# Two-layer graph attention block, then a top-two mixture of experts

A Trainium2 kernel in raw Bass, and a series of changes to it. Each change is traced through the code, then its result is given.

Each engine runs its own instruction stream in one `nc.Block`, and named semaphores order the streams against each other. For four batches of 256 rows, Vector finds each row's largest value, which `onehot` marks, and Tensor, Scalar and Vector carry the selected context through two feature layers with an ELU each, adding the gated result to `x_sb` as `xa`. Vector's statistics and Pool's power then normalise `xa`, and a 32-step expert loop pipelines `pe_up`, the Silu, `pe_pick`, the weighing and `pe_down` with fixed lags. Many float32 operands are split into a rounded `_hi` part and a `_lo` remainder, and PSUM banks and SBUF slots are reused under semaphore counts. A check computed by Vector, Scalar and Pool sets a flag that guards a `general` path with the full softmax.

## The inputs

The reference program's inputs, by name, type and shape:

~~~text
x: float32 [4, 256, 256]
ctx_512: float32 [4, 256, 64]
g_xattn: float32 [1]
g_ffn: float32 [1]
L0_xattn_W0: float32 [8, 64, 32]
L0_xattn_a_self0: float32 [8, 32]
L0_xattn_a_neigh0: float32 [8, 32]
L0_xattn_b0: float32 [8, 32]
L0_xattn_W1: float32 [8, 256, 32]
L0_xattn_a_self1: float32 [8, 32]
L0_xattn_a_neigh1: float32 [8, 32]
L0_xattn_b1: float32 [8, 32]
L0_ffn_Wg1: float32 [8, 256]
L0_ffn_Wg2: float32 [8, 8]
L0_ffn_Wup: float32 [8, 128, 256]
L0_ffn_bup: float32 [8, 128]
L0_ffn_Wdown: float32 [8, 256, 128]
L0_ffn_bdown: float32 [8, 256]
~~~

## The kernel

This version passes the check below. Parts that the changes do not touch are left out, as marked.

~~~python
from contextlib import ExitStack
import numpy as np
import concourse.bass as bass
from concourse import mybir
ALU = mybir.AluOpType
ACT = mybir.ActivationFunctionType
AX = mybir.AxisListType
F32 = mybir.dt.float32
F32R = mybir.dt.float32r
BF16 = mybir.dt.bfloat16
I32 = mybir.dt.int32
U32 = mybir.dt.uint32
P = 128
B, N, D = 4, 256, 256
FIN = 64
H, FO = 8, 32
E, HE = 8, 128
T = B * N
NT = T // P
C = N // P
STEPS = B * E
PICK_LAG = 8
DOWN_LAG = PICK_LAG + 2
SILU_SLOTS = PICK_LAG + 1
HID_SLOTS = 3
WQ = 4
EQ = E // WQ
EPS = 1e-5
MASK = 1e10
LRELU = 0.2
PK_W0, PK_B0, PK_GATE, PK_BUP, PK_WG1, PK_WG2 = 0, 256, 258, 260, 268, 284
PK = PK_WG2 + E * E
def build(nc, x, ctx_in, ctx_t, small, w1, bias_2, b0_r, b1_r, wup, wdown, bdown_2, check_w, avec, out):
    with ExitStack() as stack:
        def sb(name, shape, dt=F32):
            return stack.enter_context(nc.sbuf_tensor(name, shape, dt))
        def sem(name):
            return stack.enter_context(nc.semaphore(name))
# ... lines 39 to 117 left out
        def slots(t):
            flat = t.rearrange("p b c n -> p (b c n)") if len(t.shape) == 4 else t.rearrange("p a b -> p (a b)")
            return [flat[:, k * C * N:(k + 1) * C * N].rearrange("p (c n) -> p c n", c=C) for k in range(4)]
        gz, gexp, pr, alpha_t = slots(elu_exp[:])
        sc, sc2, alpha, gh = slots(h1[:])
        feat, fprod, gh_t, spare_slot = slots(out_sb[:])
        mask, a01_bc, a23_bc, b_bc = slots(xn[:])
# ... lines 125 to 136 left out
        bank = stack.enter_context(nc.psum_tensor("bank", [P, 8, 512], F32))
        TURN, ONCE, TWICE, FEAT0, FEAT1 = (2, 0, 2, 0), 4, 5, (6, 7, 6, 7), (1, 3, 6, 7)
        XT, ROUTE, UP, PICK, DOWN = 0, 2, (4, 5), (1, 3), (6, 7)
        x_in = [sem(f"x_in{b}") for b in range(B)]
        ctx_ld, small_ld, w1_ld, bias_ld, wup_ld, wdown_ld, bdown_ld, check_ld = (
            sem(n) for n in ("ctx_ld", "small_ld", "w1_ld", "bias_ld", "wup_ld", "wdown_ld", "bdown_ld", "check_ld"))
        raw_zero, ident_bf_rdy, ident_rdy, pick_raw, pick_rdy, consts_rdy, ones_r_rdy, gates_rdy, bias_zero = (
            sem(n) for n in ("raw_zero", "ident_bf_rdy", "ident_rdy", "pick_raw", "pick_rdy", "consts_rdy", "ones_r_rdy",
                             "gates_rdy", "bias_zero"))
        ctx_hi_rdy, ctx_lo_rdy, w0_hi_rdy, w0_lo_rdy, w1_hi_rdy, w1_lo_rdy, wup_hi_rdy, wup_lo_rdy = (
            sem(n) for n in ("ctx_hi_rdy", "ctx_lo_rdy", "w0_hi_rdy", "w0_lo_rdy", "w1_hi_rdy", "w1_lo_rdy", "wup_hi_rdy",
                             "wup_lo_rdy"))
        wdown_hi_rdy, wdown_lo_rdy, bdown_hi_rdy, bdown_lo_rdy, wg1_hi_rdy, wg1_lo_rdy, bias_hi_rdy, bias_rdy = (
            sem(n) for n in ("wdown_hi_rdy", "wdown_lo_rdy", "bdown_hi_rdy", "bdown_lo_rdy", "wg1_hi_rdy", "wg1_lo_rdy",
                             "bias_hi_rdy", "bias_rdy"))
        top_rdy, onehot_rdy, turn_mm, onehot_t_rdy, once_mm, once_rdy, twice_mm, twice_rdy = (
            sem(n) for n in ("top_rdy", "onehot_rdy", "turn_mm", "onehot_t_rdy", "once_mm", "once_rdy", "twice_mm",
                             "twice_rdy"))
        feat0_mm, neg0_rdy, exp0_rdy, h1_rdy, h1_hi_rdy, h1_lo_rdy, h1_lo2_rdy = (
            sem(n) for n in ("feat0_mm", "neg0_rdy", "exp0_rdy", "h1_rdy", "h1_hi_rdy", "h1_lo_rdy", "h1_lo2_rdy"))
        feat1_mm, neg1_rdy, exp1_rdy, elu1_rdy, xa_rdy = (
            sem(n) for n in ("feat1_mm", "neg1_rdy", "exp1_rdy", "elu1_rdy", "xa_rdy"))
        peaks_part, peaks_rdy, peaks_all_rdy, check_step, xsq_rdy, flag_step, good_rdy, flag_rdy = (
            sem(n) for n in ("peaks_part", "peaks_rdy", "peaks_all_rdy", "check_step", "xsq_rdy", "flag_step", "good_rdy",
                             "flag_rdy"))
        stat_rdy, mv_rdy, veps_rdy, rstd_rdy, xn_rdy, xt_mm, xt_hi_rdy, xt_lo_rdy = (
            sem(n) for n in ("stat_rdy", "mv_rdy", "veps_rdy", "rstd_rdy", "xn_rdy", "xt_mm", "xt_hi_rdy", "xt_lo_rdy"))
        gate_mm, gate_in_rdy, gate_h_rdy, logit_step, ldiff_rdy, lidx_rdy, lth_rdy, score_step, score_rdy, score_mm, score_t_rdy = (
            sem(n) for n in ("gate_mm", "gate_in_rdy", "gate_h_rdy", "logit_step", "ldiff_rdy", "lidx_rdy", "lth_rdy",
                             "score_step", "score_rdy", "score_mm", "score_t_rdy"))
        up_mm, pick_mm, silu_rdy, hid_rdy, hid_hi_rdy, hid_lo_rdy, down_mm, out_rdy, stored = (
            sem(n) for n in ("up_mm", "pick_mm", "silu_rdy", "hid_rdy", "hid_hi_rdy", "hid_lo_rdy", "down_mm", "out_rdy",
                             "stored"))
        g_bc_ld, g_graph_ld, g_stat, g_mv, g_vec, g_sqrt, g_feat_mm, g_feat, g_diag, g_row_mm, g_max, g_exp = (
            sem(n) for n in ("g_bc_ld", "g_graph_ld", "g_stat", "g_mv", "g_vec", "g_sqrt", "g_feat_mm", "g_feat", "g_diag",
                             "g_row_mm", "g_max", "g_exp"))
        g_alpha, g_alpha_mm, g_alpha_t, g_out_mm, g_z, g_neg, g_zexp, g_h, g_h_mm, g_h_t, g_xa = (
            sem(n) for n in ("g_alpha", "g_alpha_mm", "g_alpha_t", "g_out_mm", "g_z", "g_neg", "g_zexp", "g_h", "g_h_mm",
                             "g_h_t", "g_xa"))
        block = stack.enter_context(nc.Block())
        VEC_HEAD = 5
        VEC_LAYER = 4 + H * VEC_HEAD
        VEC_GRAPH = 6 + 2 * VEC_LAYER
        LOGIT_STEPS = 2 + C
        SCORE_STEPS = 9
        def pair(b):
            return slice(C * b, C * b + C)
# ... lines 184 to 198 left out
        def _(sp):
# ... lines 200 to 220 left out
            def general():
                sp.dma_start(b_bc[:, 0, :], b0_r.broadcast_to([P, H * FO])).then_inc(g_bc_ld, 16)
                sp.dma_start(b_bc[:, 1, :], b1_r.broadcast_to([P, H * FO])).then_inc(g_bc_ld, 16)
                for k in range(4):
                    sp.dma_start(a_bc[k][:, 0, :], avec[k].rearrange("h o -> (h o)").rearrange("(a n) -> a n", a=1)
                                 .broadcast_to([P, H * FO])).then_inc(g_bc_ld, 16)
                with sp.Fori(0, B) as b:
                    sp.wait_ge(g_xa, b + 1)
                    sp.dma_start(ctxt_b, ctx_t[:, bass.ds(b * N, N)]).then_inc(g_graph_ld, 16)
                store(1)
            on_general(sp, general)
        def row_power(pool, run, b):
            nb = run * B + b
            pool.wait_ge(mv_rdy, (nb + 1) * C)
            nc.gpsimd.tensor_scalar(veps[:, pair(b)], mv[:, pair(b), 1], EPS, None, ALU.add).then_inc(veps_rdy, 1)
            pool.wait_ge(veps_rdy, nb + 1)
            nc.gpsimd.tensor_tensor(rstd[:, pair(b)], veps[:, pair(b)], powers[:, 0:C], ALU.pow).then_inc(rstd_rdy, 1)
        def scores(pool, run, b):
            nb = run * B + b
            r = pair(b)
            done = [nb * SCORE_STEPS]
            def link(ins, chained=True):
                done[0] += 1
                ins.then_inc(score_step, 1)
                if chained:
                    pool.wait_ge(score_step, done[0])
            pool.wait_ge(lidx_rdy, C * (nb + 1))
            link(nc.gpsimd.tensor_copy(lidx_f[:, r, 0:2], lidx[:, r, 0:2]))
            pool.wait_ge(lth_rdy, nb + 1)
            link(nc.gpsimd.tensor_scalar(prob[:, 0, r], lth[:, r], 0.5, 0.5, ALU.mult, ALU.add), False)
            link(nc.gpsimd.tensor_scalar(prob[:, 1, r], lth[:, r], -0.5, 0.5, ALU.mult, ALU.add))
            for k in range(2):
                for t in range(C * b, C * b + C):
                    link(nc.gpsimd.tensor_scalar(hit[:, k, t, :], expert_no[:], lidx_f[:, t, k:k + 1], prob[:, k, t:t + 1],
                                                 ALU.is_equal, ALU.mult), k == 1 and t == C * b + C - 1)
            link(nc.gpsimd.tensor_tensor(score[:, r, :], hit[:, 0, r, :], hit[:, 1, r, :], ALU.add))
            link(nc.gpsimd.tensor_copy(score_hi[:, r, :], score[:, r, :]))
            if run >= 1:
                pool.wait_ge(score_mm, run * B)
            nc.gpsimd.tensor_copy(score_parts[:, r, 0:E], score_hi[:, r, :].bitcast(F32)).then_inc(score_rdy, 1)
            nc.gpsimd.tensor_tensor(score_parts[:, r, E:2 * E], score[:, r, :], score_hi[:, r, :].bitcast(F32),
                                    ALU.subtract).then_inc(score_rdy, 1)
            assert done[0] == (nb + 1) * SCORE_STEPS
        @block.gpsimd
        def _(pool):
# ... lines 266 to 288 left out
            pool.wait_ge(w1_hi_rdy, 1)
            nc.gpsimd.tensor_tensor(w1_lo[:], w1_sb[:], w1_hi[:].bitcast(F32), ALU.subtract).then_inc(w1_lo_rdy, 1)
            def wup_part(q):
                cols, _ = quarter(q)
                pool.wait_ge(wup_hi_rdy, q + 1)
                nc.gpsimd.tensor_tensor(wup_lo[:, :, cols], wup_sb[:, :, cols], wup_hi[:, :, cols].bitcast(F32),
                                        ALU.subtract).then_inc(wup_lo_rdy, 1)
            def wdown_part(q):
                _, es = quarter(q)
                pool.wait_ge(wdown_hi_rdy, q + 1)
                nc.gpsimd.tensor_tensor(wdown_lo[:, es, :], wdown_sb[:, es, :], wdown_hi[:, es, :].bitcast(F32),
                                        ALU.subtract).then_inc(wdown_lo_rdy, 1)
            wup_part(0)
            wup_part(1)
            row_power(pool, 0, 0)
            pool.wait_ge(h1_hi_rdy, 3)
            nc.gpsimd.tensor_tensor(h1_lo[:, 2, :, :], h1[:, 2, :, :], h1_hi[:, 2, :, :].bitcast(F32),
                                    ALU.subtract).then_inc(h1_lo2_rdy, 1)
            wup_part(2)
            row_power(pool, 0, 1)
            wup_part(3)
            scores(pool, 0, 0)
            row_power(pool, 0, 2)
            wdown_part(0)
            wdown_part(1)
            row_power(pool, 0, 3)
            wdown_part(2)
            wdown_part(3)
            scores(pool, 0, 1)
            done = [0]
            def link(ins):
                done[0] += 1
                ins.then_inc(check_step, 1)
                pool.wait_ge(check_step, done[0])
            def tt(o, a, b, op):
                link(nc.gpsimd.tensor_tensor(o, a, b, op))
            def ts(o, a, *rest):
                link(nc.gpsimd.tensor_scalar(o, a, *rest))
# ... lines 327 to 342 left out
            def check_rows():
                pool.wait_ge(xsq_rdy, NT)
                ts(rms[:], xsq[:], 1.0 / D, EPS, ALU.mult, ALU.add)
                tt(rms[:], rms[:], powers[:, NT:2 * NT], ALU.pow)
                tt(lead[:], top[:, :, 0], top[:, :, 1], ALU.subtract)
                ts(size[:], top[:, :, 0], -1.0, 0.0, ALU.mult, ALU.max)
                ts(good[:], top[:, :, 0], 0.0, None, ALU.max)
# ... lines 350 to 353 left out
                tt(need[:], need[:], size[:], ALU.add)
                tt(lead[:], lead[:], need[:], ALU.subtract)
                ts(good[:], lead[:], 0.0, None, ALU.is_gt)
                nc.gpsimd.partition_all_reduce(good_all[:], good[:], P, bass.bass_isa.ReduceOp.add).then_inc(good_rdy, 1)
# ... lines 358 to 361 left out
            def general():
                for b in range(B):
                    row_power(pool, 1, b)
                for b in range(B):
                    scores(pool, 1, b)
            on_general(pool, general)
        def act_xt(act, run, b):
            act.wait_ge(xt_mm, run * B + b + 1)
            nc.scalar.copy(xt_hi[:, b, :, :], both(XT)).then_inc(xt_hi_rdy, 1)
        def act_gate(act, run, b):
            act.wait_ge(gate_in_rdy, run * B + b + 1)
            nc.scalar.activation(gate_h[:, pair(b), :], gate_in[:, pair(b), :], ACT.Tanh).then_inc(gate_h_rdy, 1)
        def act_diff(act, run, b):
            act.wait_ge(ldiff_rdy, run * B + b + 1)
            nc.scalar.activation(lth[:, pair(b)], ldiff[:, pair(b)], ACT.Tanh, scale=0.5).then_inc(lth_rdy, 1)
        def act_silu(act, run, k):
            n = run * STEPS + k
            act.wait_ge(up_mm, n + 1)
            if n >= SILU_SLOTS:
                act.wait_ge(hid_rdy, n - SILU_SLOTS + 1)
            nc.scalar.activation(act_out[:, n % SILU_SLOTS, :], bank[:, UP[n % 2], 0:N], ACT.Silu,
                                 bias=bup_sb[:, k % E:k % E + 1]).then_inc(silu_rdy, 1)
        def act_hid(act, run, k):
            n = run * STEPS + k
            act.wait_ge(hid_rdy, n + 1)
            if n >= HID_SLOTS:
                act.wait_ge(down_mm, n - HID_SLOTS + 1)
            nc.scalar.copy(hid_hi[:, n % HID_SLOTS, :], hid[:, n % 2, :]).then_inc(hid_hi_rdy, 1)
        def act_experts(act, run, extra):
            for i in range(STEPS + PICK_LAG):
                b, e = i // E, i % E
                if i < STEPS:
                    act_silu(act, run, i)
                    if b >= 1 and e == 1:
                        act_gate(act, run, b)
                    if e == 1 + min(b, 1):
                        act_diff(act, run, b)
                for step in extra.get(i, ()):
                    step()
                if i >= PICK_LAG:
                    act_hid(act, run, i - PICK_LAG)
                if e == 4 and b + 1 < B:
                    act_xt(act, run, b + 1)
                if run == 0 and 12 <= i < 12 + NT:
                    t = i - 12
                    nc.scalar.activation(out_sq(t), x_sb[:, t, :], ACT.Square, accum_out=xsq[:, t:t + 1]).then_inc(xsq_rdy, 1)
        def out_sq(t):
            return h1[:, t // 2, t % 2, :]
        @block.scalar
        def _(act):
# ... lines 412 to 415 left out
            def turned(b):
                act.wait_ge(turn_mm, b + 1)
                nc.scalar.copy(onehot_t[:, b, :, :], turned_bank(b)).then_inc(onehot_t_rdy, 1)
            def once_copy(b):
                act.wait_ge(once_mm, b + 1)
                nc.scalar.copy(once[:, b, :, :], bank[:, ONCE, 0:N].rearrange("p (c n) -> p c n", c=C)).then_inc(once_rdy, 1)
            def twice_copy(b):
                act.wait_ge(twice_mm, b + 1)
                nc.scalar.copy(twice[:, b, :], bank[:, TWICE, 0:N]).then_inc(twice_rdy, 1)
            def exp0(b):
                act.wait_ge(feat0_mm, b + 1)
                nc.scalar.activation(elu_exp[:, b, :, :], both(FEAT0[b]), ACT.Relu, scale=-1.0).then_inc(neg0_rdy, 1)
                act.wait_ge(neg0_rdy, b + 1)
                nc.scalar.activation(elu_exp[:, b, :, :], elu_exp[:, b, :, :], ACT.Exp, scale=-1.0).then_inc(exp0_rdy, 1)
            def h1_part(b):
                act.wait_ge(h1_rdy, b + 1)
                nc.scalar.copy(h1_hi[:, b, :, :], h1[:, b, :, :]).then_inc(h1_hi_rdy, 1)
            def exp1(b):
                act.wait_ge(feat1_mm, b + 1)
                nc.scalar.activation(elu_exp[:, b, :, :], both(FEAT1[b]), ACT.Relu, scale=-1.0).then_inc(neg1_rdy, 1)
                act.wait_ge(neg1_rdy, b + 1)
                nc.scalar.activation(elu_exp[:, b, :, :], elu_exp[:, b, :, :], ACT.Exp, scale=-1.0).then_inc(exp1_rdy, 1)
            def wup_part(q):
                cols, _ = quarter(q)
                act.wait_ge(wup_ld, 16)
                nc.scalar.copy(wup_hi[:, :, cols], wup_sb[:, :, cols]).then_inc(wup_hi_rdy, 1)
            def wdown_part(q):
                _, es = quarter(q)
                act.wait_ge(wdown_ld, 16)
                nc.scalar.copy(wdown_hi[:, es, :], wdown_sb[:, es, :]).then_inc(wdown_hi_rdy, 1)
# ... lines 446 to 453 left out
            nc.scalar.activation(gates[:], small_sb[:, PK_GATE:PK_BUP], ACT.Tanh).then_inc(gates_rdy, 1)
            turned(2)
            once_copy(1)
            act.wait_ge(w1_ld, 16)
            nc.scalar.copy(w1_hi[:], w1_sb[:]).then_inc(w1_hi_rdy, 1)
            exp0(0)
            twice_copy(1)
            once_copy(2)
            turned(3)
            h1_part(0)
            exp0(1)
            twice_copy(2)
            once_copy(3)
            wup_part(0)
            h1_part(1)
            wup_part(1)
            exp1(0)
            twice_copy(3)
            exp0(2)
            exp1(1)
            h1_part(2)
            exp0(3)
            wup_part(2)
            h1_part(3)
            exp1(2)
            act_xt(act, 0, 0)
            wup_part(3)
            wdown_part(0)
            exp1(3)
            act_gate(act, 0, 0)
            act_experts(act, 0, {2: [lambda: wdown_part(1)], 4: [lambda: wdown_part(2)], 6: [lambda: wdown_part(3)]})
            def general():
                with act.Fori(0, B) as b:
                    act.wait_ge(g_vec, b * VEC_GRAPH + 1)
                    nc.scalar.activation(grstd[:], gve[:], ACT.Sqrt).then_inc(g_sqrt, 1)
                    for l in range(2):
                        act.wait_ge(g_feat_mm, b * 2 + (l + 1))
                        nc.scalar.copy(feat, bank[:, 0, :]).then_inc(g_feat, 1)
                        with act.Fori(0, H) as h:
                            turn = b * (2 * H) + h + (l * H + 1)
                            act.wait_ge(g_max, turn)
                            for c in range(C):
                                nc.scalar.activation(pr[:, c, :], sc2[:, c, :], ACT.Exp, bias=nmax[:, c:c + 1],
                                                     accum_out=psum_p[:, c:c + 1]).then_inc(g_exp, 1)
                            act.wait_ge(g_alpha_mm, turn)
                            nc.scalar.copy(alpha_t, bank[:, 2, :]).then_inc(g_alpha_t, 1)
                        act.wait_ge(g_z, b * 2 + (l + 1))
                        nc.scalar.activation(gneg, gz, ACT.Relu, scale=-1.0).then_inc(g_neg, 1)
                        act.wait_ge(g_neg, b * 2 + (l + 1))
                        nc.scalar.activation(gexp, gneg, ACT.Exp, scale=-1.0).then_inc(g_zexp, 1)
                        if l == 0:
                            act.wait_ge(g_h_mm, b + 1)
                            nc.scalar.copy(gh_t, bank[:, 4, :]).then_inc(g_h_t, 1)
                act_xt(act, 1, 0)
                act_gate(act, 1, 0)
                act_experts(act, 1, {})
            on_general(act, general)
        def pe_xt(pe, run, b):
            nb = run * B + b
            if nb == 0:
                pe.wait_ge(ident_rdy, 1)
            else:
                pe.wait_ge(xt_lo_rdy, nb)
            pe.wait_ge(xn_rdy, C * (nb + 1))
            for c in range(C):
                for t in range(C):
                    mm = nc.tensor.transpose(both(XT)[:, c, t * P:(t + 1) * P], xn[:, C * b + t, c * P:(c + 1) * P], ident[:])
            mm.then_inc(xt_mm, 1)
        def pe_gate(pe, run, b):
            nb = run * B + b
            if nb == 0:
                pe.wait_ge(wg1_lo_rdy, 1)
            else:
                pe.wait_ge(score_t_rdy, nb)
            pe.wait_ge(xt_lo_rdy, nb + 1)
# ... lines 529 to 535 left out
        def pe_score(pe, run, b):
            pe.wait_ge(score_rdy, 2 * (run * B + b + 1))
            for t in range(C):
                mm = nc.tensor.transpose(bank[0:2 * E, ROUTE, t * P:(t + 1) * P], score_parts[:, C * b + t, :], ident[:])
            mm.then_inc(score_mm, 1)
        def pe_up(pe, run, k):
# ... lines 542 to 544 left out
            if n >= 2:
                pe.wait_ge(silu_rdy, n - 1)
            if n < E and n % EQ == 0:
                pe.wait_ge(wup_lo_rdy, n // EQ + 1)
            dst = bank[:, UP[n % 2], 0:N]
# ... lines 550 to 566 left out
        def pe_down(pe, run, k):
# ... lines 568 to 570 left out
            if n == 0:
                pe.wait_ge(bdown_lo_rdy, 1)
            if n < E and n % EQ == 0:
                pe.wait_ge(wdown_lo_rdy, n // EQ + 1)
            if e == 0 and nb < 2:
                pe.wait_ge(elu1_rdy, 3 + nb)
            if e == 0 and nb >= 2:
                pe.wait_ge(out_rdy, (nb - 1) * C)
            pe.wait_ge(hid_hi_rdy, n + 1)
# ... lines 580 to 591 left out
        def pe_experts(pe, run):
            for i in range(STEPS + DOWN_LAG):
                b, e = i // E, i % E
                if i < STEPS:
                    pe_up(pe, run, i)
                if PICK_LAG <= i < STEPS + PICK_LAG:
                    pe_pick(pe, run, i - PICK_LAG)
                if i >= DOWN_LAG:
                    pe_down(pe, run, i - DOWN_LAG)
                if e == 4 and b + 1 < B:
                    pe_xt(pe, run, b + 1)
                if e == 5 and b < B:
                    pe_score(pe, run, b)
                if e == 7 and b + 1 < B:
                    pe_gate(pe, run, b + 1)
        @block.tensor
        def _(pe):
            def turn(b):
                if b == 0:
                    pe.wait_ge(ident_bf_rdy, 1)
                if b >= 2:
# ... lines 613 to 619 left out
            def once_part(b):
                if b == 0:
                    pe.wait_ge(ctx_lo_rdy, 1)
                else:
                    pe.wait_ge(once_rdy, b)
                pe.wait_ge(onehot_t_rdy, b + 1)
# ... lines 626 to 638 left out
            def feat0(b):
# ... lines 640 to 643 left out
                if b >= 2:
                    pe.wait_ge(h1_rdy, b - 1)
                pe.wait_ge(twice_rdy, b + 1)
                for c in range(C):
                    dst = bank[:, FEAT0[b], c * N:(c + 1) * N]
                    nc.tensor.matmul(dst, bias_parts[:, 0, c * P:(c + 1) * P], ones_r[:], start=True, stop=False)
                    nc.tensor.matmul(dst, w0_hi[:, c * P:(c + 1) * P], twice[:, b, :], start=False, stop=False)
                    mm = nc.tensor.matmul(dst, w0_lo[:, c * P:(c + 1) * P], twice[:, b, :], start=False, stop=True)
                mm.then_inc(feat0_mm, 1)
            def feat1(b):
                if b == 0:
                    pe.wait_ge(w1_lo_rdy, 1)
                if b == 2:
                    pe.wait_ge(h1_lo2_rdy, 1)
                else:
                    pe.wait_ge(h1_lo_rdy, b + 1 - b // 3)
                for t in range(C):
                    dst = bank[:, FEAT1[b], t * D:(t + 1) * D]
                    nc.tensor.matmul(dst, ones_r[:, 0:P], bias_parts[:, 1, :], start=True, stop=False)
                    for c in range(C):
                        rows = slice(t * P, (t + 1) * P)
                        nc.tensor.matmul(dst, h1_hi[:, b, c, rows], w1_hi[:, c, :], start=False, stop=False)
                        nc.tensor.matmul(dst, h1_hi[:, b, c, rows], w1_lo[:, c, :], start=False, stop=False)
                        mm = nc.tensor.matmul(dst, h1_lo[:, b, c, rows], w1_hi[:, c, :], start=False, stop=(c == C - 1))
                mm.then_inc(feat1_mm, 1)
            turn(0)
# ... lines 670 to 691 left out
            def general():
                with pe.Fori(0, B) as b:
                    for l in range(2):
                        if l == 0:
                            pe.wait_ge(g_graph_ld, b * 16 + 16)
                        else:
                            pe.wait_ge(g_h_t, b + 1)
                        for j in range(C):
                            dst = bank[:, 0, j * D:(j + 1) * D]
                            if l == 0:
                                mm = nc.tensor.matmul(dst, ctxt_b[:, j * P:(j + 1) * P], w0_sb[0:FIN, :], start=True, stop=True)
                            else:
                                for c in range(C):
                                    mm = nc.tensor.matmul(dst, gh_t[:, c, j * P:(j + 1) * P], w1_sb[:, c, :],
                                                          start=(c == 0), stop=(c == C - 1))
                        mm.then_inc(g_feat_mm, 1)
                        with pe.Fori(0, H) as h:
                            turn = b * (2 * H) + h + (l * H + 1)
                            pe.wait_ge(g_diag, turn)
                            for j in range(C):
                                mm = nc.tensor.matmul(bank[:, 1, j * P:(j + 1) * P], ones[:], diag[:, j, :],
                                                      start=True, stop=True)
                            mm.then_inc(g_row_mm, 1)
                            pe.wait_ge(g_alpha, turn * 2)
                            for i in range(C):
                                for j in range(C):
                                    mm = nc.tensor.transpose(bank[:, 2, j * N + i * P:j * N + (i + 1) * P],
                                                             alpha[:, i, j * P:(j + 1) * P], ident[:])
                            mm.then_inc(g_alpha_mm, 1)
                            pe.wait_ge(g_alpha_t, turn)
                            for i in range(C):
                                for j in range(C):
                                    mm = nc.tensor.matmul(bank[:, 3, bass.ds(h * FO + i * D, FO)],
                                                          alpha_t[:, j, i * P:(i + 1) * P],
                                                          feat[:, j, bass.ds(h * FO, FO)],
                                                          start=(j == 0), stop=(j == C - 1))
                            mm.then_inc(g_out_mm, 1)
                        if l == 0:
                            pe.wait_ge(g_h, b * 2 + 1)
                            for i in range(C):
                                for c in range(C):
                                    mm = nc.tensor.transpose(bank[:, 4, c * N + i * P:c * N + (i + 1) * P],
                                                             gh[:, i, c * P:(c + 1) * P], ident[:])
                            mm.then_inc(g_h_mm, 1)
                pe_xt(pe, 1, 0)
                pe_gate(pe, 1, 0)
                pe_experts(pe, 1)
            on_general(pe, general)
        def dve_stats(dve, run, b):
            for t in range(C * b, C * b + C):
                nc.vector.bn_stats(stat[:, t, :], xa[:, t, :]).then_inc(stat_rdy, 1)
            for t in range(C * b, C * b + C):
                dve.wait_ge(stat_rdy, NT * run + t + 1)
                nc.vector.bn_aggr(mv[:, t, :], stat[:, t, :]).then_inc(mv_rdy, 1)
        def dve_norm(dve, run, b):
            dve.wait_ge(rstd_rdy, run * B + b + 1)
            for t in range(C * b, C * b + C):
                nc.vector.tensor_scalar(xn[:, t, :], xa[:, t, :], mv[:, t, 0:1], rstd[:, t:t + 1],
                                        ALU.subtract, ALU.mult).then_inc(xn_rdy, 1)
        def dve_xt(dve, run, b):
            dve.wait_ge(xt_hi_rdy, run * B + b + 1)
            nc.vector.tensor_tensor(xt_lo[:, b, :, :], both(XT), xt_hi[:, b, :, :].bitcast(F32), ALU.subtract).then_inc(xt_lo_rdy, 1)
        def dve_gate_sum(dve, run, b):
            dve.wait_ge(gate_mm, run * B + b + 1)
            nc.vector.tensor_reduce(gate_in[:, pair(b), :],
                                    bank[:, ROUTE, 0:C * 2 * E].rearrange("p (t k e) -> p t e k", t=C, k=2),
                                    AX.X, ALU.add).then_inc(gate_in_rdy, 1)
        def dve_logits(dve, run, b):
            nb = run * B + b
            r = pair(b)
            done = [nb * LOGIT_STEPS]
            def link(ins, chained=True):
                done[0] += 1
                ins.then_inc(logit_step, 1)
                if chained:
                    dve.wait_ge(logit_step, done[0])
            dve.wait_ge(gate_h_rdy, nb + 1)
            link(nc.vector.tensor_tensor(gate_prod[:],
                                         gate_h[:, r, :].rearrange("p t (a k) -> p t a k", a=1).broadcast_to([P, C, E, E]),
                                         wg2_sb.rearrange("p (a e) k -> p a e k", a=1).broadcast_to([P, C, E, E]), ALU.mult))
            link(nc.vector.tensor_reduce(logits[:, r, :], gate_prod[:], AX.X, ALU.add))
            for t in range(C * b, C * b + C):
                link(nc.vector.max(ltop[:, t, :], logits[:, t, :]), t == C * b + C - 1)
            nc.vector.tensor_tensor(ldiff[:, r], ltop[:, r, 0], ltop[:, r, 1], ALU.subtract).then_inc(ldiff_rdy, 1)
            for t in range(C * b, C * b + C):
                nc.vector.max_index(lidx[:, t, :], ltop[:, t, :], logits[:, t, :]).then_inc(lidx_rdy, 1)
            assert done[0] == (nb + 1) * LOGIT_STEPS
        def dve_scores(dve, run, b):
            dve.wait_ge(score_mm, run * B + b + 1)
            nc.vector.tensor_copy(score_t[:, b, :], bank[0:2 * E, ROUTE, 0:N]).then_inc(score_t_rdy, 1)
# ... lines 782 to 790 left out
        def dve_weigh_lo(dve, run, k):
# ... lines 792 to 795 left out
            nc.vector.tensor_tensor(hid_lo[:, n % HID_SLOTS, :], hid[:, n % 2, :], hid_hi[:, n % HID_SLOTS, :].bitcast(F32),
                                    ALU.subtract).then_inc(hid_lo_rdy, 1)
        def dve_finish(dve, run, b):
            dve.wait_ge(down_mm, (run * B + b + 1) * E)
            if run == 1 and b == 0:
                dve.wait_ge(stored, 16 * B)
            for t in range(C):
                nc.vector.scalar_tensor_tensor(out=out_sb[:, C * b + t, :], in0=bank[:, DOWN[b % 2], t * D:(t + 1) * D],
                                               scalar=gates[:, 1:2], in1=xa[:, C * b + t, :],
                                               op0=ALU.mult, op1=ALU.add).then_inc(out_rdy, 1)
        def dve_experts(dve, run, extra):
            for i in range(STEPS + PICK_LAG + 1):
                b, e = i // E, i % E
                if e == 0 and 1 <= b < B:
                    dve_gate_sum(dve, run, b)
                if PICK_LAG <= i < STEPS + PICK_LAG:
                    dve_weigh(dve, run, i - PICK_LAG)
                if i > PICK_LAG:
                    dve_weigh_lo(dve, run, i - PICK_LAG - 1)
                if e == 1 and 1 <= b < B:
                    dve_logits(dve, run, b)
                for step in extra.get(i, ()):
                    step()
                if e == 3 and b >= 2:
                    dve_finish(dve, run, b - 2)
                if e == 5 and b + 1 < B:
                    dve_xt(dve, run, b + 1)
                if e == 6 and b < B:
                    dve_scores(dve, run, b)
                if e == 7 and b + 2 < B:
                    dve_norm(dve, run, b + 2)
            dve_finish(dve, run, B - 1)
        @block.vector
        def _(dve):
            nc.vector.memset(bias_sb[:], 0.0).then_inc(bias_zero, 1)
            nc.vector.memset(ones_r[:].bitcast(F32), 1.0).then_inc(ones_r_rdy, 1)
            nc.vector.memset(peaks[:], 0.0).then_inc(peaks_part, 1)
            def rows_top(b):
                dve.wait_ge(x_in[b], 16)
                for t in range(C * b, C * b + C):
                    nc.vector.max(top[:, t, :], x_sb[:, t, :]).then_inc(top_rdy, 1)
                for t in range(C * b, C * b + C if b < B - 1 else C * b):
                    dve.wait_ge(top_rdy, t + 1)
                    nc.vector.tensor_scalar(onehot[:, t, :], x_sb[:, t, :], top[:, t, 0:1], None,
                                            ALU.is_equal).then_inc(onehot_rdy, 1)
            def elu0(b):
                dve.wait_ge(exp0_rdy, b + 1)
                nc.vector.scalar_tensor_tensor(out=h1[:, b, :, :], in0=elu_exp[:, b, :, :], scalar=-1.0,
                                               in1=both(FEAT0[b]), op0=ALU.add, op1=ALU.max).then_inc(h1_rdy, 1)
            def elu0_lo(b):
                dve.wait_ge(h1_hi_rdy, b + 1)
                nc.vector.tensor_tensor(h1_lo[:, b, :, :], h1[:, b, :, :], h1_hi[:, b, :, :].bitcast(F32),
                                        ALU.subtract).then_inc(h1_lo_rdy, 1)
            def elu1(b):
                dve.wait_ge(exp1_rdy, b + 1)
                nc.vector.scalar_tensor_tensor(out=elu_exp[:, b, :, :], in0=elu_exp[:, b, :, :], scalar=-1.0,
                                               in1=both(FEAT1[b]), op0=ALU.add, op1=ALU.max).then_inc(elu1_rdy, 1)
            def gated(b):
                dve.wait_ge(elu1_rdy, b + 1)
                if b == 0:
                    dve.wait_ge(gates_rdy, 1)
                nc.vector.scalar_tensor_tensor(out=xa[:, pair(b), :], in0=elu_exp[:, b, :, :], scalar=gates[:, 0:1],
                                               in1=x_sb[:, pair(b), :], op0=ALU.mult, op1=ALU.add).then_inc(xa_rdy, 1)
            def stats(b):
                dve.wait_ge(xa_rdy, b + 1)
                dve_stats(dve, 0, b)
            rows_top(0)
            dve.wait_ge(ctx_hi_rdy, 1)
            nc.vector.tensor_tensor(ctx_parts[:, :, FIN:2 * FIN], ctx_sb[:], ctx_parts[:, :, 0:FIN].bitcast(F32),
                                    ALU.subtract).then_inc(ctx_lo_rdy, 1)
            rows_top(1)
            dve.wait_ge(small_ld, 16)
            dve.wait_ge(w0_hi_rdy, 1)
            nc.vector.tensor_tensor(w0_lo[:], w0_sb, w0_hi[:].bitcast(F32), ALU.subtract).then_inc(w0_lo_rdy, 1)
            rows_top(2)
            dve.wait_ge(bias_hi_rdy, 1)
            nc.vector.tensor_tensor(bias_parts[32:33, :, :], bias_sb[32:33, :, :], bias_parts[32:33, :, :].bitcast(F32),
                                    ALU.subtract).then_inc(bias_rdy, 1)
            rows_top(3)
            nc.vector.tensor_copy(wg1_parts[:, :, 0:E], wg1_sb).then_inc(wg1_hi_rdy, 1)
            dve.wait_ge(wg1_hi_rdy, 1)
            nc.vector.tensor_tensor(wg1_parts[:, :, E:2 * E], wg1_sb, wg1_parts[:, :, 0:E].bitcast(F32),
                                    ALU.subtract).then_inc(wg1_lo_rdy, 1)
            dve.wait_ge(pick_raw, 2)
            nc.vector.tensor_copy(pick[:], pick_f).then_inc(pick_rdy, 1)
            elu0(0)
            elu0_lo(0)
            elu0(1)
            dve.wait_ge(bdown_ld, 16)
            nc.vector.tensor_copy(bdown_hi[:], bdown_sb[:]).then_inc(bdown_hi_rdy, 1)
            elu0_lo(1)
            dve.wait_ge(bdown_hi_rdy, 1)
            nc.vector.tensor_tensor(bdown_lo[:], bdown_sb[:], bdown_hi[:].bitcast(F32), ALU.subtract).then_inc(bdown_lo_rdy, 1)
            elu1(0)
            gated(0)
            elu0(2)
            stats(0)
            elu1(1)
            dve_norm(dve, 0, 0)
            elu0(3)
            gated(1)
            elu0_lo(3)
            dve_xt(dve, 0, 0)
            elu1(2)
            stats(1)
            dve_gate_sum(dve, 0, 0)
            gated(2)
            elu1(3)
            dve_logits(dve, 0, 0)
            dve_norm(dve, 0, 1)
            def check_peaks():
                w0t = check_sb[:, 0:C * FIN].rearrange("p (c k) -> p c k", c=C)
                w1t = check_sb[:, C * FIN:].rearrange("p (c k) -> p c k", c=C)
                dve.wait_ge(check_ld, 32)
                dve.wait_ge(peaks_part, 1)
                nc.vector.tensor_reduce(peaks[:, 0:1], ctx_sb[:], AX.XY, ALU.max, apply_absolute_value=True).then_inc(peaks_part, 1)
                nc.vector.tensor_reduce(colsum[:, 0:2], w0t, AX.X, ALU.add, apply_absolute_value=True).then_inc(peaks_part, 1)
                nc.vector.tensor_reduce(colsum[:, 2:4], w1t, AX.X, ALU.add, apply_absolute_value=True).then_inc(peaks_part, 1)
                nc.vector.tensor_reduce(peaks[0:H, 3:7], a_sb[:], AX.X, ALU.add, apply_absolute_value=True).then_inc(peaks_part, 1)
                nc.vector.tensor_reduce(peaks[:, 7:8], b0_sb, AX.X, ALU.max, apply_absolute_value=True).then_inc(peaks_part, 1)
                dve.wait_ge(peaks_part, 6)
                nc.vector.tensor_reduce(peaks[:, 1:3], colsum[:].rearrange("p (k c) -> p k c", c=2), AX.X, ALU.max
                                        ).then_inc(peaks_rdy, 1)
            def check_flag():
                dve.wait_ge(good_rdy, 1)
                nc.vector.tensor_reduce(flag_f[:], good_all[:], AX.X, ALU.min).then_inc(flag_step, 1)
                dve.wait_ge(flag_step, 1)
                nc.vector.tensor_scalar(flag_f[:], flag_f[:], float(P), None, ALU.is_lt).then_inc(flag_step, 1)
                dve.wait_ge(flag_step, 2)
                nc.vector.tensor_copy(flag[:], flag_f[:]).then_inc(flag_rdy, 1)
            dve_experts(dve, 0, {0: [lambda: stats(2)], 1: [lambda: gated(3)], 2: [lambda: stats(3)], 11: [check_peaks],
                                 STEPS: [check_flag]})
            def general():
                nc.vector.memset(nmax[:], 0.0).then_inc(g_xa, 1)
                for t in range(NT):
                    nc.vector.bn_stats(xstat[:, t, :], x_sb[:, t, :]).then_inc(g_stat, 1)
                for t in range(NT):
                    dve.wait_ge(g_stat, t + 1)
                    nc.vector.bn_aggr(xmv[:, t, :], xstat[:, t, :]).then_inc(g_mv, 1)
                dve.wait_ge(g_mv, NT)
                with dve.Fori(0, B) as b:
                    def link(ins, base):
                        ins.then_inc(g_vec, 1)
                        dve.wait_ge(g_vec, base)
# ... lines 940 to 943 left out
                    for c in range(C):
                        rows = x_sb[:, bass.ds(b * C + c, 1), :].rearrange("p a n -> p (a n)")
                        link(nc.vector.tensor_scalar(mask[:, c, :], rows, xmv[:, bass.ds(b * C + c, 1), 0],
                                                     grstd[:, c:c + 1], ALU.subtract, ALU.mult), g0 + (3 + c))
                    link(nc.vector.tensor_scalar(mask, mask, -1.0, 1.0, ALU.mult, ALU.add), g0 + 5)
                    link(nc.vector.tensor_scalar(mask, mask, -MASK, None, ALU.mult), g0 + 6)
# ... lines 950 to 1000 left out
_OUT = ("out", (B, N, D))
def kernel(x, ctx_512, g_xattn, g_ffn, L0_xattn_W0, L0_xattn_a_self0, L0_xattn_a_neigh0, L0_xattn_b0, L0_xattn_W1,
# ... lines 1003 to 1006 left out
    def a(v):
        return np.asarray(v)
    def by_partition(v):
        return v.reshape(-1, P, v.shape[-1]).transpose(1, 0, 2).reshape(P, -1)
# ... lines 1011 to 1040 left out
    for name, v in arrays.items():
        feed[f"in_{name}"] = np.ascontiguousarray(v)
        args.append(nc.dram_tensor(f"in_{name}", v.shape, mybir.dt.from_np(v.dtype), kind="ExternalInput").ap())
    args.append(nc.dram_tensor(_OUT[0], _OUT[1], F32, kind="ExternalOutput").ap())
# ... lines 1045 to 1052 left out
~~~

## The check

Each version is built for the chip and then run in the instruction-level simulator with its race detector on. The run must end, and the outputs must be finite and agree with the reference within bounds. A version can fail by a data race (a PSUM bank conflict among them), a semaphore race, a deadlock, NaN or inf, wrong values, a read of memory that it has not written, or a refusal by the build. The simulator fills memory that was never written with NaN and refuses most reads of bytes that still belong to an earlier tile.

## Change 1, to the kernel above

This one passes the check and is taken as given; a later change starts from it.

~~~diff
--- before.py
+++ after.py
@@ -152,8 +152,8 @@
         top_rdy, onehot_rdy, turn_mm, onehot_t_rdy, once_mm, once_rdy, twice_mm, twice_rdy = (
             sem(n) for n in ("top_rdy", "onehot_rdy", "turn_mm", "onehot_t_rdy", "once_mm", "once_rdy", "twice_mm",
                              "twice_rdy"))
-        feat0_mm, neg0_rdy, exp0_rdy, h1_rdy, h1_hi_rdy, h1_lo_rdy, h1_lo2_rdy = (
-            sem(n) for n in ("feat0_mm", "neg0_rdy", "exp0_rdy", "h1_rdy", "h1_hi_rdy", "h1_lo_rdy", "h1_lo2_rdy"))
+        feat0_mm, neg0_rdy, exp0_rdy, h1_rdy, h1_hi_rdy, h1_lo_rdy = (
+            sem(n) for n in ("feat0_mm", "neg0_rdy", "exp0_rdy", "h1_rdy", "h1_hi_rdy", "h1_lo_rdy"))
         feat1_mm, neg1_rdy, exp1_rdy, elu1_rdy, xa_rdy = (
             sem(n) for n in ("feat1_mm", "neg1_rdy", "exp1_rdy", "elu1_rdy", "xa_rdy"))
         peaks_part, peaks_rdy, peaks_all_rdy, check_step, xsq_rdy, flag_step, good_rdy, flag_rdy = (
@@ -301,19 +301,16 @@
             wup_part(0)
             wup_part(1)
             row_power(pool, 0, 0)
-            pool.wait_ge(h1_hi_rdy, 3)
-            nc.gpsimd.tensor_tensor(h1_lo[:, 2, :, :], h1[:, 2, :, :], h1_hi[:, 2, :, :].bitcast(F32),
-                                    ALU.subtract).then_inc(h1_lo2_rdy, 1)
             wup_part(2)
+            wup_part(3)
             row_power(pool, 0, 1)
-            wup_part(3)
+            wdown_part(0)
             scores(pool, 0, 0)
+            wdown_part(1)
             row_power(pool, 0, 2)
-            wdown_part(0)
-            wdown_part(1)
-            row_power(pool, 0, 3)
             wdown_part(2)
             wdown_part(3)
+            row_power(pool, 0, 3)
             scores(pool, 0, 1)
             done = [0]
             def link(ins):
@@ -387,17 +384,15 @@
             if n >= HID_SLOTS:
                 act.wait_ge(down_mm, n - HID_SLOTS + 1)
             nc.scalar.copy(hid_hi[:, n % HID_SLOTS, :], hid[:, n % 2, :]).then_inc(hid_hi_rdy, 1)
-        def act_experts(act, run, extra):
+        def act_experts(act, run):
             for i in range(STEPS + PICK_LAG):
                 b, e = i // E, i % E
                 if i < STEPS:
                     act_silu(act, run, i)
                     if b >= 1 and e == 1:
                         act_gate(act, run, b)
-                    if e == 1 + min(b, 1):
+                    if b >= 1 and e == 2:
                         act_diff(act, run, b)
-                for step in extra.get(i, ()):
-                    step()
                 if i >= PICK_LAG:
                     act_hid(act, run, i - PICK_LAG)
                 if e == 4 and b + 1 < B:
@@ -460,28 +455,32 @@
             twice_copy(1)
             once_copy(2)
             turned(3)
+            wup_part(0)
             h1_part(0)
             exp0(1)
             twice_copy(2)
             once_copy(3)
-            wup_part(0)
+            wup_part(1)
             h1_part(1)
-            wup_part(1)
             exp1(0)
             twice_copy(3)
             exp0(2)
+            wup_part(2)
             exp1(1)
             h1_part(2)
             exp0(3)
-            wup_part(2)
+            wup_part(3)
+            wdown_part(0)
             h1_part(3)
             exp1(2)
             act_xt(act, 0, 0)
-            wup_part(3)
-            wdown_part(0)
+            wdown_part(1)
             exp1(3)
             act_gate(act, 0, 0)
-            act_experts(act, 0, {2: [lambda: wdown_part(1)], 4: [lambda: wdown_part(2)], 6: [lambda: wdown_part(3)]})
+            wdown_part(2)
+            act_diff(act, 0, 0)
+            wdown_part(3)
+            act_experts(act, 0)
             def general():
                 with act.Fori(0, B) as b:
                     act.wait_ge(g_vec, b * VEC_GRAPH + 1)
@@ -506,7 +505,8 @@
                             nc.scalar.copy(gh_t, bank[:, 4, :]).then_inc(g_h_t, 1)
                 act_xt(act, 1, 0)
                 act_gate(act, 1, 0)
-                act_experts(act, 1, {})
+                act_diff(act, 1, 0)
+                act_experts(act, 1)
             on_general(act, general)
         def pe_xt(pe, run, b):
             nb = run * B + b
@@ -600,7 +600,7 @@
                     pe_down(pe, run, i - DOWN_LAG)
                 if e == 4 and b + 1 < B:
                     pe_xt(pe, run, b + 1)
-                if e == 5 and b < B:
+                if e == 6 and b < B:
                     pe_score(pe, run, b)
                 if e == 7 and b + 1 < B:
                     pe_gate(pe, run, b + 1)
@@ -653,10 +653,7 @@
             def feat1(b):
                 if b == 0:
                     pe.wait_ge(w1_lo_rdy, 1)
-                if b == 2:
-                    pe.wait_ge(h1_lo2_rdy, 1)
-                else:
-                    pe.wait_ge(h1_lo_rdy, b + 1 - b // 3)
+                pe.wait_ge(h1_lo_rdy, b + 1)
                 for t in range(C):
                     dst = bank[:, FEAT1[b], t * D:(t + 1) * D]
                     nc.tensor.matmul(dst, ones_r[:, 0:P], bias_parts[:, 1, :], start=True, stop=False)
@@ -820,10 +817,10 @@
                     dve_finish(dve, run, b - 2)
                 if e == 5 and b + 1 < B:
                     dve_xt(dve, run, b + 1)
-                if e == 6 and b < B:
+                if e == 6 and b + 2 < B:
+                    dve_norm(dve, run, b + 2)
+                if e == 7 and b < B:
                     dve_scores(dve, run, b)
-                if e == 7 and b + 2 < B:
-                    dve_norm(dve, run, b + 2)
             dve_finish(dve, run, B - 1)
         @block.vector
         def _(dve):
@@ -867,10 +864,10 @@
             dve.wait_ge(small_ld, 16)
             dve.wait_ge(w0_hi_rdy, 1)
             nc.vector.tensor_tensor(w0_lo[:], w0_sb, w0_hi[:].bitcast(F32), ALU.subtract).then_inc(w0_lo_rdy, 1)
-            rows_top(2)
             dve.wait_ge(bias_hi_rdy, 1)
             nc.vector.tensor_tensor(bias_parts[32:33, :, :], bias_sb[32:33, :, :], bias_parts[32:33, :, :].bitcast(F32),
                                     ALU.subtract).then_inc(bias_rdy, 1)
+            rows_top(2)
             rows_top(3)
             nc.vector.tensor_copy(wg1_parts[:, :, 0:E], wg1_sb).then_inc(wg1_hi_rdy, 1)
             dve.wait_ge(wg1_hi_rdy, 1)
@@ -891,6 +888,7 @@
             elu0(2)
             stats(0)
             elu1(1)
+            elu0_lo(2)
             dve_norm(dve, 0, 0)
             elu0(3)
             gated(1)
~~~

## Change 2, on top of change 1

~~~diff
--- before.py
+++ after.py
@@ -893,14 +893,14 @@
             elu0(3)
             gated(1)
             elu0_lo(3)
+            stats(1)
+            elu1(2)
             dve_xt(dve, 0, 0)
-            elu1(2)
-            stats(1)
+            gated(2)
+            dve_norm(dve, 0, 1)
             dve_gate_sum(dve, 0, 0)
-            gated(2)
             elu1(3)
             dve_logits(dve, 0, 0)
-            dve_norm(dve, 0, 1)
             def check_peaks():
                 w0t = check_sb[:, 0:C * FIN].rearrange("p (c k) -> p c k", c=C)
                 w1t = check_sb[:, C * FIN:].rearrange("p (c k) -> p c k", c=C)
@@ -921,7 +921,7 @@
                 nc.vector.tensor_scalar(flag_f[:], flag_f[:], float(P), None, ALU.is_lt).then_inc(flag_step, 1)
                 dve.wait_ge(flag_step, 2)
                 nc.vector.tensor_copy(flag[:], flag_f[:]).then_inc(flag_rdy, 1)
-            dve_experts(dve, 0, {0: [lambda: stats(2)], 1: [lambda: gated(3)], 2: [lambda: stats(3)], 11: [check_peaks],
+            dve_experts(dve, 0, {0: [lambda: stats(2)], 1: [lambda: gated(3)], 2: [lambda: stats(3)], 20: [check_peaks],
                                  STEPS: [check_flag]})
             def general():
                 nc.vector.memset(nmax[:], 0.0).then_inc(g_xa, 1)
~~~

The change reorders Vector's calls between `elu0_lo(3)` and `dve_logits(dve, 0, 0)`, putting `stats(1)`, `elu1(2)` and `dve_norm(dve, 0, 1)` earlier, and moves `check_peaks` from step 11 to step 20. Two things are to be checked: whether `rstd_rdy` for batch 1 can arrive without work Vector does after that wait, and whether `peaks_rdy` at step 20 leaves Pool's later `scores` free of a circular wait.

`dve_norm(dve, 0, 1)` waits for `rstd_rdy` 2 from Pool's `row_power(pool, 0, 1)`. Pool gets there through its four `wup_part` calls and `row_power(pool, 0, 0)`, so it needs `wup_hi_rdy` 4 and `mv_rdy` 4. Scalar queues all four `wup_part` calls before `exp1(2)`, and `elu1(2)`, ahead of the norm, has awaited that as `exp1_rdy` 3. `stats(1)` supplies `mv_rdy` 4, also ahead. The calls after the wait raise `gate_in_rdy`, `elu1_rdy` 4 and `lidx_rdy`, which lie off this path.

`check_peaks` awaits the load `check_ld` 32 and Vector's own `peaks_part`: 1 from the memset, 6 after five reductions. Pool runs through `scores(pool, 0, 1)` on `wup_hi_rdy`, `wdown_hi_rdy`, `mv_rdy`, `lidx_rdy` and `lth_rdy`, giving `rstd_rdy` 4 and `score_rdy` 4. Before step 20 Vector asks for `rstd_rdy` 4 at step 14 and `score_mm` 2 at step 15. Batch 2's scores are first demanded by `pe_score` at step 22 and `dve_scores` at step 23. Vector's step 20 weighs expert step 12, whose `pe_pick` Tensor issues at its own step 20, so `peaks_rdy` waits for neither and no circle closes.

Verdict: it passes the check.

Result: the version passed the check.

## Change 3, to the kernel above

~~~diff
--- before.py
+++ after.py
@@ -871,6 +871,7 @@
             dve.wait_ge(bias_hi_rdy, 1)
             nc.vector.tensor_tensor(bias_parts[32:33, :, :], bias_sb[32:33, :, :], bias_parts[32:33, :, :].bitcast(F32),
                                     ALU.subtract).then_inc(bias_rdy, 1)
+            rows_top(2)
             rows_top(3)
             nc.vector.tensor_copy(wg1_parts[:, :, 0:E], wg1_sb).then_inc(wg1_hi_rdy, 1)
             dve.wait_ge(wg1_hi_rdy, 1)
@@ -891,6 +892,7 @@
             elu0(2)
             stats(0)
             elu1(1)
+            elu0_lo(2)
             dve_norm(dve, 0, 0)
             elu0(3)
             gated(1)
~~~

The change adds a `rows_top(2)` call after the `bias_parts` subtraction and an `elu0_lo(2)` call after `elu1(1)` on Vector. Two things are to be checked: whether the `top_rdy` and `onehot_rdy` counts still match the rows written and read, and whether the `h1_lo_rdy` count that `feat1(3)` awaits is reached only after `h1_lo` of batch 3 is written.

`rows_top(2)` stands before `dve.wait_ge(bias_hi_rdy, 1)` and now again after the `bias_parts` subtraction. The first call's two `max` give `top_rdy` 5 and 6, and its compare for row 4 reads `top[:, t, 0:1]`. The compare for row 5 waits for `top_rdy` 6, covering both `max` but not the row 4 compare. The second call's `max` then writes row 4 of `top` under `x_in[b]` alone, with no wait on the compare's `onehot_rdy`. The write is unordered against the read. `top_rdy` also reaches 7 and 8 with rows 6 and 7 unwritten. A chip would put equal numbers back into row 4, but the detector refuses the overwrite.

The added `elu0_lo(2)` precedes `elu0_lo(3)`, so `h1_lo_rdy` reaches 3 with batch 2. `feat1(3)` waits for `b + 1 - b // 3`, which is 3, so it may read `h1_lo` of batch 3 unwritten; that would harm a chip. Pool also still writes batch 2. Both faults come from `elu0_lo(2)`, which follows `elu1(1)` on Vector, so the race on `top` is met first.

Verdict: it fails with a data race.

Result: the version failed with a data race.

~~~text
RaceCondition: Single-core race (core 0)
WRITE(top) without proper synchronization with prior op READ(top) which is DVE instruction #16, but this WRITE is only synchronized with DVE instructions through #15.
Prior Instruction I-2621 : DVE TensorScalarPtr wait:S[top_rdy]>=5 out=[dt.bfloat16@onehot_set+1024:[[2048, 128], [1, 256]]] in=[dt.float32@x_sb_set+1024:[[2048, 128], [1, 256]], dt.float32@top_set+32:[[64, 128], [1, 1]]] op0=AluOpType.is_equal reverse0=False op1=AluOpType.bypass reverse1=False apply_transpose=False is_tensor_scalar_addr=False is_scalar_tensor_tensor=False is_tensor_tensor_scan=False negate_second_output=False  update:S[onehot_rdy]++1
Current Instruction I-2627 : DVE Max wait:S[x_in2]>=16 out=[dt.float32@top_set+32:[[64, 128], [1, 8]]] in=[dt.float32@x_sb_set+1024:[[2048, 128], [1, 256]]]  update:S[top_rdy]++1
~~~

## Change 4, to the kernel above

~~~diff
--- before.py
+++ after.py
@@ -470,10 +470,12 @@
             exp1(0)
             twice_copy(3)
             exp0(2)
+            wup_part(2)
             exp1(1)
             h1_part(2)
             exp0(3)
-            wup_part(2)
+            wup_part(3)
+            wdown_part(0)
             h1_part(3)
             exp1(2)
             act_xt(act, 0, 0)
~~~

The change moves Scalar's `wup_part(2)` ahead of `exp1(1)` and inserts `wup_part(3)` and `wdown_part(0)` calls before `h1_part(3)`, leaving the calls after `act_xt` in place. Two things are to be checked: whether every write of `wup_hi` is ordered against its readers on Pool and Tensor, and whether each `wdown_hi_rdy` count reached in Pool's `wdown_part` means that quarter of `wdown_hi` is written.

Scalar calls `wup_part(3)` before `h1_part(3)` and again after `act_xt(act, 0, 0)`, so `wup_hi_rdy` reaches 5 and the last quarter of `wup_hi` is written twice. Pool's `wup_part(3)` waits for 4, met by the first write. Pool arrives there behind `row_power(pool, 0, 1)`, whose `mv_rdy` 4 comes from `stats(1)`, behind `dve_xt(dve, 0, 0)` and so behind Scalar's `act_xt(act, 0, 0)`. Scalar's next instruction is the second write, and no count Pool awaits covers it: Pool reads the quarter while Scalar may be writing it. Tensor's `wup_lo_rdy` 4 alone would leave the same gap, but `pe_up` also waits there for `silu_rdy` 5, which Scalar raises after the second write. The repeat stores equal numbers from `wup_sb`, so this overlap alone would spare a chip.

`wdown_part(0)` also runs twice, raising `wdown_hi_rdy` to 2 with only quarter 0 written. Pool's `wdown_part(1)` waits for 2, while Scalar writes quarter 1 at step 2 of `act_experts`, so it can read bytes not yet written, which would harm a chip. It stands after `wup_part(3)` in Pool's queue, so the race on `wup_hi` is met first.

Verdict: it fails with a data race.

Result: the version failed with a data race.

~~~text
RaceCondition: Single-core race (core 0)
READ(wup_hi) without proper synchronization with prior op WRITE(wup_hi) which is Activation instruction #43, but this READ is only synchronized with Activation instructions through #42.
Prior Instruction I-486 : ACT TensorCopy wait:S[wup_ld]>=16 out=[dt.float32r@wup_hi_set+768:[[2048, 128], [1024, 2], [1, 256]]] in=[dt.float32@wup_sb_set+768:[[2048, 128], [1024, 2], [1, 256]]]  update:S[wup_hi_rdy]++1
Current Instruction I-161 :  PL TensorTensor wait:S[wup_hi_rdy]>=4 out=[dt.float32r@wup_lo_set+768:[[2048, 128], [1024, 2], [1, 256]]] in=[dt.float32@wup_sb_set+768:[[2048, 128], [1024, 2], [1, 256]], dt.float32@wup_hi_set+768:[[2048, 128], [1024, 2], [1, 256]]] op=AluOpType.subtract  update:S[wup_lo_rdy]++1
~~~
